# A change to a kernel

A Trainium2 kernel in raw Bass. Each change is traced through the code before it is run; then its result is given, and at the end why.

## The inputs

From the reference program:

~~~python
kernel_name = 'mk_gnn_resnorm_d1_gnn_r64_e00aa3'
~~~

The reference program's inputs, by name, type and shape:

~~~text
x: float32 [20000, 512]
src: int32 [5000]
dst: int32 [5000]
L0_gnn_Wl0: float32 [512, 512]
L0_gnn_bl0: float32 [512]
L0_gnn_Wr0: float32 [512, 512]
L0_gnn_g0: float32 [512]
L0_gnn_b0: float32 [512]
L0_gnn_Wl1: float32 [512, 512]
L0_gnn_bl1: float32 [512]
L0_gnn_Wr1: float32 [512, 512]
L0_gnn_g1: float32 [512]
L0_gnn_b1: float32 [512]
L0_gnn_Wl2: float32 [512, 512]
L0_gnn_bl2: float32 [512]
L0_gnn_Wr2: float32 [512, 512]
L0_gnn_g2: float32 [512]
L0_gnn_b2: float32 [512]
L0_gnn_a_prelu: float32 [1]
~~~

## The kernel

This version passes the check below. Parts that the changes do not touch are left out, as marked.

~~~python
from contextlib import ExitStack
import numpy as np
import concourse.bass as bass
from concourse import mybir
P = 128
ALU = mybir.AluOpType
ACT = mybir.ActivationFunctionType
F32 = mybir.dt.float32
F32R = mybir.dt.float32r
BF16 = mybir.dt.bfloat16
I32 = mybir.dt.int32
L = 3
EPS = 1e-5
FAR = 65536.0
APART = 1048576.0
EDGES = P - 1
def reach(eng, sem, count):
# ... lines 18 to 24 stand in the diff
    EP = ET * P
    NT = -(-(N + ET) // P)
    assert D == 512 and ET % 2 == 0 and NT > ET and N < 2 ** 15
    edge_units = [(t, t + 1) for t in range(0, ET, 2)]
    plain_units = [tuple(range(t, min(t + 2, NT))) for t in range(ET, NT, 2)]
    UL = len(edge_units) + len(plain_units)
    UNITS = L * UL
# ... lines 32 to 39 left out
    EDGE_AT = [l * UL + ORDER.index(tiles) for l in range(L) for tiles in edge_units]
    class Unit:
        def __init__(self, no):
            self.no = no
            self.exists = 0 <= no < UNITS
            if not self.exists:
                return
            self.l, self.pos = divmod(no, UL)
            self.tiles = ORDER[self.pos]
            self.n = len(self.tiles)
            self.edge = self.tiles[0] < ET
            self.ahead = NT * self.l + AHEAD[self.pos]
            self.upto = self.ahead + self.n
            self.r2, self.r3 = no % 2, no % 3
            self.eno = len(edge_units) * self.l + self.tiles[0] // 2
            self.ring, self.lap = self.pos % OB, self.pos // OB
            self.o_ahead, self.o_upto = self.ahead - NT * (L - 1), self.upto - NT * (L - 1)
# ... lines 57 to 63 left out
    with ExitStack() as ctx:
        def sb(name, shape, dt=F32, where=ctx):
            return where.enter_context(nc.sbuf_tensor(name, shape, dt))
        def sem(name):
            return ctx.enter_context(nc.semaphore(name))
        OB = 6
        wide = [P, KC, D]
        w_hi, w_lo = [None] * (2 * L), [None] * (2 * L)
        for w in range(2, 2 * L):
            w_hi[w], w_lo[w] = sb(f"w_hi{w}", wide, F32R), sb(f"w_lo{w}", wide, F32R)
        stage = sb("stage", wide)
        w_neg = sb("w_neg", [P, KC])
        ident = sb("ident", [P, P])
# ... lines 77 to 91 stand in the diff
        hT_lo = [sb(f"hT_lo{i}", [P, 2, KC, P], F32R) for i in range(2)]
# ... lines 93 to 106 stand in the diff
        same = [sb(f"same{i}", [P, P]) for i in range(2)]
        over = [sb(f"over{i}", [P, P]) for i in range(2)]
        sumT = [sb(f"sumT{i}", [P, KC, P]) for i in range(2)]
        sT_hi = [sb(f"sT_hi{i}", [P, KC, P], F32R) for i in range(2)]
        sT_lo = [sb(f"sT_lo{i}", [P, KC, P], F32R) for i in range(2)]
# ... lines 112 to 121 left out
        is_end = sb("is_end", [P, ET])
        apart = sb("apart", [P, ET])
        offs = sb("offs", [P, ET])
        rank = sb("rank", [P, ET])
# ... lines 126 to 132 left out
        zeros = sb("zeros", [P, ET])
# ... lines 134 to 144 left out
        edge_rows = room[0][:, 0:3 * P].bitcast(I32).rearrange("t (c p) -> t c p", c=3)
        rowf = room[0][:, 3 * P:6 * P].rearrange("t (c p) -> t c p", c=3)
        rows_out = room[0][:, 6 * P:8 * P].rearrange("t (c p) -> t c p", c=2)
        edge_no, first, run = room[1][:, 0:P], room[1][:, P:2 * P], room[1][:, 2 * P:3 * P]
        runs_ahead = sb("runs_ahead", [1, ET + 1])
        ahead_col = sb("ahead_col", [ET, 1])
        TRI, TILE_ROW, PLACE_ROW = 0, P, P + NT + 1
        EDGE_NO, SLOT_NO, DEAD = 2 * P + NT + 1, 2 * P + NT + 1 + ET, 2 * P + 2 * NT + 1 + ET
        tri = const[:, TRI:TRI + P]
# ... lines 154 to 160 left out
        o_sb = [sb(f"o_sb{i}", [P, 2, D]) for i in range(OB)]
        ps_t = ctx.enter_context(nc.psum_tensor("ps_t", [P, 2, D], F32))
        ps_z = [ctx.enter_context(nc.psum_tensor(f"ps_z{i}", [P, 2, D], F32)) for i in range(2)]
# ... lines 164 to 169 stand in the diff
        BATCHES = -(-ET // BATCH)
        KNOWN_SLOT = [EDGE_AT[BATCH // 2 * b] - 4 for b in range(BATCHES)]
        EARLY, HALF = 18, 11
        NODE_SLOT = [2 + t if t < EARLY else EDGE_AT[(t - EARLY) // 2] + 1 + t % 2 for t in range(ET)]
        PLACES = EDGE_AT[1:HALF] + [T + i for T in EDGE_AT[HALF:len(edge_units)] for i in range(3)] + [UL, UL + 1, UL + 2]
        PUT_SLOT = PLACES[:ET]
        COUNT_SLOT = 0
        COUNTS_A_SLOT = 3
        TABLE_SLOT = COUNT_SLOT + 1 + -(-ET // COUNTS_A_SLOT)
# ... lines 179 to 190 stand in the diff
        nodes_found = [sem(f"nodes_found{b}") for b in range(BATCHES)]
        slots_put, src_found, keys_known = sem("slots_put"), sem("src_found"), sem("keys_known")
        nodes_known, table_turned, table_done = sem("nodes_known"), sem("table_turned"), sem("table_done")
        x_in = [[sem(f"x_in{i}_{j}") for j in range(2)] for i in range(3)]
        h_in = [sem(f"h_in{i}") for i in range(3)]
# ... lines 196 to 211 stand in the diff
            def load_weight(w):
                if w == 1:
                    sp.wait_ge(turned, 1)
                if w > 0:
                    sp.wait_ge(w_low, KC * w)
                sp.dma_start(stage[:], wT[w].rearrange("(c p) k -> p c k", p=P)).then_inc(stage_in, 16)
            def spread(vector, count):
                return vector.rearrange("(a d) -> a d", a=1).to_broadcast([count, vector.shape[0]])
            def store_x(u):
                if u.l > 0:
                    return
                for j in range(u.n):
                    sp.wait_ge(x_in[u.r3][j], 16 * (u.no // 3 + 1))
                sp.dma_start(rows(xp_dram, u), hin[u.r3][:, 0:u.n, :]).then_inc(xp_stored[u.r3], 16)
            def load_h(u):
# ... lines 227 to 229 left out
                sp.wait_ge(turned, u.no - 2)
                sp.wait_ge(h_stored[source % 3], 16 * (source // 3 + 1))
                if u.no - 3 < UL:
                    sp.wait_ge(xp_stored[u.r3], 16 * uses(u.r3, 3, UL))
                sp.dma_start(hin[u.r3][:, 0:u.n, :], rows(h_dram[u.l - 1], u)).then_inc(h_in[u.r3], 16)
            def load_rowtab(u):
                if not u.edge:
                    return
                if u.eno == 0:
                    sp.wait_ge(rowtab_stored, 16)
# ... lines 240 to 244 left out
            def store_h(u):
                if u.l == L - 1:
                    return
                sp.wait_ge(h_done, u.no + 1)
                sp.dma_start(rows(h_dram[u.l], u), hout[u.r3][:, 0:u.n, :]).then_inc(h_stored[u.r3], 16)
            def load_residual(u):
                if u.l < L - 1:
                    return
                if u.pos == 0:
                    sp.wait_ge(z_ready, NT)
                    for r in range(3):
                        sp.wait_ge(xp_stored[r], 16 * uses(r, 3, UL))
                for j in range(2):
                    reach(sp, o_put[u.ring][j], 16 * u.lap)
                sp.dma_start(o_sb[u.ring][:, 0:u.n, :], rows(xp_dram, u)).then_inc(xr_in[u.ring], 16)
            sp.dma_start(edge_cols[:], edge_cols_in).then_inc(cols_in, 16)
            sp.dma_start(const[:], const_in).then_inc(const_in_sem, 16)
            sp.dma_start(ident[:], ident_in).then_inc(ident_in_sem, 16)
            load_weight(0)
# ... lines 264 to 273 stand in the diff
                sp.dma_start(shift[:, l, :], spread(b[l], P)).then_inc(affine_in, 16)
            sp.wait_ge(table_done, 1)
# ... lines 276 to 283 stand in the diff
                for w, at in W_SLOT.items():
                    if T == at - 4:
                        load_weight(w)
                if T == TABLE_SLOT + 2:
                    sp.wait_ge(table_done, 3)
                    sp.dma_start(slot_dram[0:P * P, :].rearrange("(t p) c -> t (p c)", p=P),
# ... lines 290 to 292 left out
        def tensor_program(pe):
# ... lines 294 to 305 left out
            def turn(u):
                if u.l == 0:
                    for j in range(u.n):
                        pe.wait_ge(x_in[u.r3][j], 16 * (u.no // 3 + 1))
                else:
                    pe.wait_ge(h_in[u.r3], 16 * (u.no // 3 + 1 - uses(u.r3, 3, UL)))
                reach(pe, low, u.no)
                for j in range(u.n):
                    for k in range(KC):
                        mm = pe.transpose(ps_t[:, j, k * P:(k + 1) * P], hin[u.r3][:, j, k * P:(k + 1) * P], ident[:])
                mm.then_inc(turned, 1)
            def sum_messages(u, j):
# ... lines 318 to 322 left out
                pe.wait_ge(m_in[j], 16 * (u.eno + 1))
                reach(pe, e_carry, 2 * u.eno + j - 1)
                for k in range(KC):
# ... lines 326 to 337 stand in the diff
                    return
                if j == 0:
# ... lines 340 to 353 stand in the diff
                if not u.edge:
                    return
# ... lines 356 to 380 stand in the diff
                    turn(ahead)
                for i in range(ET):
                    if T == COUNT_SLOT + 1 + i // COUNTS_A_SLOT:
# ... lines 384 to 396 left out
                if T == TABLE_SLOT + 1:
                    pe.wait_ge(count_read, 2)
                    turn_table([(0, P), (P, NT)])
        def scalar_program(act):
            def center(w, c):
# ... lines 402 to 409 stand in the diff
                act.wait_ge(w_mean, KC * w + c + 1)
# ... lines 411 to 420 stand in the diff
                act.wait_ge(turned, u.no + 1)
                reach(act, z_ready, Unit(u.no - 2).upto if u.no >= 2 else 0)
                nc.scalar.copy(hT_hi[u.r2][:, 0:u.n].rearrange("p j k n -> p (j k n)"),
                               ps_t[:, 0:u.n, :].rearrange("p j d -> p (j d)")).then_inc(high, 1)
# ... lines 425 to 451 stand in the diff
                act.wait_ge(e_carry, 2 * u.eno + j + 1)
                if u.eno > 0:
                    before = Unit(EDGE_AT[u.eno - 1])
                    act.wait_ge(z_ready, before.ahead + j + 1)
                nc.scalar.copy(sT_hi[j][:], sumT[j][:]).then_inc(e_high, 1)
            def sign_tile(t):
                i = ET + t
                act.wait_ge(counted, i - HB + 1)
# ... lines 460 to 520 stand in the diff
                for t in range(ET):
                    if T == COUNT_SLOT + t // COUNTS_A_SLOT:
                        if t == 0:
                            act.wait_ge(keys_known, 1)
                        sign_tile(t)
                if ahead.exists:
# ... lines 527 to 531 left out
        def gpsimd_program(pool):
            def add_diagonal(w):
                pool.wait_ge(stage_in, 16 * (w + 1))
                pool.wait_ge(ident_in_sem, 16)
                for c in range(KC):
                    diag = stage[:, c, c * P:(c + 1) * P]
                    ins = nc.gpsimd.tensor_tensor(diag, diag, ident[:], ALU.add)
                ins.then_inc(w_diag, 1)
            def gather_x(u):
# ... lines 541 to 546 left out
                for j, t in enumerate(u.tiles):
                    pool.indirect_dma_start(hin[u.r3][:, j, :], None, x,
                                            bass.IndirectOffsetOnAxis(node_get[:, t:t + 1], 0)).then_inc(x_in[u.r3][j], 16)
# ... lines 550 to 557 left out
            def gather_messages(u):
# ... lines 559 to 562 left out
                if u.l > 0 and u.tiles[0] == 0:
                    for r in range(3):
                        pool.wait_ge(h_stored[r], 16 * uses(r, 3, UL * u.l))
                reach(pool, e_summed, 2 * u.eno)
                for j, t in enumerate(u.tiles):
# ... lines 568 to 591 stand in the diff
                for j, t in enumerate(u.tiles):
                    pool.wait_ge(o_done, u.o_ahead + j + 1)
                    pool.indirect_dma_start(out, bass.IndirectOffsetOnAxis(node_put[:, t:t + 1], 0),
                                            o_sb[u.ring][:, j, :], None,
# ... lines 596 to 609 stand in the diff
                    u = Unit(T + ahead)
                    if u.exists:
                        stage_(u)
                for t in range(ET):
                    if T == NODE_SLOT[t]:
# ... lines 615 to 618 left out
                    if T == PUT_SLOT[t]:
                        if t == 0:
                            pool.wait_ge(slot_stored, 32)
                        if t % BATCH == 0:
                            pool.wait_ge(nodes_known, 2 + t // BATCH)
                        pool.indirect_dma_start(slot_dram, bass.IndirectOffsetOnAxis(node_put[:, t:t + 1], 0),
# ... lines 625 to 631 stand in the diff
            for ring in range(OB):
                for j in range(2):
                    pool.wait_ge(o_put[ring][j], 16 * len([p for p in range(ring, UL, OB) if len(ORDER[p]) > j]))
        def vector_program(dve):
            steps = [0, 0]
            def then(ins):
                steps[0] += 1
                ins.then_inc(prep, 1)
                dve.wait_ge(prep, steps[0])
            def then_row(ins):
                steps[1] += 1
                ins.then_inc(row_step, 1)
                dve.wait_ge(row_step, steps[1])
# ... lines 645 to 655 left out
            def split_weight(w, c):
                dve.wait_ge(w_high, KC * w + c + 1)
                nc.vector.scalar_tensor_tensor(w_lo[w][:, c, :], stage[:, c, :], w_neg[:, c:c + 1],
                                               w_hi[w][:, c, :].bitcast(F32), ALU.add, ALU.subtract).then_inc(w_low, 1)
            def find_edge_nodes(b):
                at = slice(BATCH * b, min(BATCH * (b + 1), ET))
                dve.wait_ge(nodes_found[b], 16 * len(range(ET)[at]))
# ... lines 663 to 665 left out
                then(nc.vector.tensor_tensor(offs[:, at], offs[:, at], fcol[:, at], ALU.add))
                then(nc.vector.tensor_scalar(node_get[:, at], offs[:, at], 0.0, float(N - 1), ALU.max, ALU.min))
                nc.vector.tensor_tensor(node_put[:, at], offs[:, at], dead_far[:, at], ALU.add).then_inc(nodes_known, 1)
            def take_low(u):
                dve.wait_ge(high, u.no + 1)
                nc.vector.tensor_tensor(hT_lo[u.r2][:, 0:u.n].rearrange("p j k n -> p (j k n)"),
# ... lines 672 to 695 stand in the diff
                dve.wait_ge(rt_in, 16 * (u.eno + 1))
                reach(dve, e_summed, 2 * u.eno)
                for j, t in enumerate(u.tiles):
                    nc.vector.scalar_tensor_tensor(over[j][:], rowtab[:, j, 0, :], dlast[:, t:t + 1], rowtab[:, j, 1, :],
                                                   ALU.is_equal, ALU.mult)
                    nc.vector.scalar_tensor_tensor(same[j][:], rowtab[:, j, 0, :], dcol[:, t:t + 1], rowtab[:, j, 1, :],
                                                   ALU.is_equal, ALU.mult).then_inc(e_same, 1)
            def carry(u, j):
# ... lines 704 to 706 left out
                if u.tiles[j] == 0:
                    nc.vector.tensor_copy(sumT[j][:].rearrange("p k n -> p (k n)"), ps_s[j][:]).then_inc(e_carry, 1)
# ... lines 709 to 713 left out
                for k in range(KC):
                    ins = nc.vector.scalar_tensor_tensor(sumT[j][:, k, :], over[j][:], sumT[1 - j][:, k, P - 1:P],
                                                         ps_s[j][:, k * P:(k + 1) * P], ALU.mult, ALU.add)
                ins.then_inc(e_carry, 1)
            def take_sum_low(u, j):
# ... lines 719 to 721 left out
                nc.vector.tensor_tensor(sT_lo[j][:], sumT[j][:], sT_hi[j][:].bitcast(F32), ALU.subtract).then_inc(e_low, 1)
            def out_sum(u):
                if u.l < L - 1:
                    return
# ... lines 726 to 739 stand in the diff
            then(nc.vector.tensor_copy(ncol[:], edge_cols[:, 1, :]))
            then(nc.vector.tensor_tensor(is_end[:], dcol[:], ncol[:], ALU.not_equal))
            dve.wait_ge(const_in_sem, 16)
            then(nc.vector.tensor_scalar(apart[:], is_end[:], -APART, APART, ALU.mult, ALU.add))
            then(nc.vector.tensor_copy(tile_row, const[:, TILE_ROW:TILE_ROW + NT + 1]))
# ... lines 745 to 754 stand in the diff
            for i in range(ET):
                split_tile(i)
            then(nc.vector.tensor_scalar(table[:], slot_no, total[:, 0:1], None, ALU.subtract))
            dve.wait_ge(counted, ET)
            then(nc.vector.tensor_tensor(table[:], table[:], count_a, ALU.add))
            steps[0] += 1
            nc.vector.tensor_tensor(table[:], table[:], count_b, ALU.subtract).then_inc(prep, 1)
# ... lines 762 to 771 left out
            nc.vector.tensor_copy(table_int[0:ET, 0, :], ps_s[0][0:ET, 0:P]).then_inc(table_done, 1)
            then(nc.vector.tensor_tensor(key[1][:], dcol[:], apart[:], ALU.add))
            split_key(1)
            then(nc.vector.tensor_scalar(key_hi[1][:], key_hi[1][:], -1.0, -0.5, ALU.mult, ALU.add))
            nc.vector.tensor_scalar(key_lo[1][:], key_lo[1][:], -1.0, 0.5, ALU.mult, ALU.add).then_inc(keys_known, 1)
            dve.wait_ge(rows_in, 16 * 3)
            then_row(nc.vector.tensor_copy(rowf, edge_rows))
            then_row(nc.vector.tensor_tensor(first, rowf[:, 0, :], rowf[:, 1, :], ALU.not_equal))
# ... lines 780 to 789 stand in the diff
            nc.vector.memset(rows_out[:, 1, P - 1:P], 1.0)
# ... lines 791 to 807 stand in the diff
                if u.exists:
                    take_sum_low(u, 0)
                    take_sum_low(u, 1)
# ... lines 811 to 827 stand in the diff
                if T == TABLE_SLOT:
                    then(nc.vector.tensor_scalar(table[:], slot_no, total[:, 0:1], float(-EP // 2), ALU.add, ALU.add))
                    dve.wait_ge(counted, 2 * ET)
                    for part_, scale in ((signs_a[:, 0:NT], -0.25), (signs_a[:, 1:NT + 1], -0.25),
# ... lines 832 to 835 left out
                if T == TABLE_SLOT + 2:
                    dve.wait_ge(table_turned, 2)
                    nc.vector.tensor_copy(table_int[:, 0, :], ps_s[0][:, 0:P]).then_inc(table_done, 1)
                    nc.vector.tensor_copy(table_int[0:NT - P, 1, :], ps_s[0][0:NT - P, P:2 * P]).then_inc(table_done, 1)
# ... lines 840 to 845 left out
def kernel(**inputs):
# ... lines 847 to 850 left out
    def given(name, array):
        array = np.ascontiguousarray(array)
        arrays[f"in_{name}"] = array
        return nc.dram_tensor(f"in_{name}", array.shape, mybir.dt.from_np(array.dtype), kind="ExternalInput").ap()
    x_in, src_in, dst_in = inputs["x"], np.asarray(inputs["src"]), np.asarray(inputs["dst"])
    N, E = x_in.shape[0], src_in.shape[0]
    ET = -(-E // EDGES)
# ... lines 858 to 865 left out
    after = np.append(dst_in[1:], np.int32(-5)).astype(np.int32)
    ahead = np.append(np.int32(-6), dst_in[:-1]).astype(np.int32)
# ... lines 868 to 871 left out
    edge_rows = np.stack([d_row, p_row, tiled(after, -2, -7)], 1)
    number = np.arange(ET * EDGES, dtype=np.float32).reshape(ET, EDGES)
    number = np.concatenate([number, number[:, -1:]], 1)
# ... lines 875 to 878 left out
    const = np.concatenate([np.triu(np.ones((P, P), np.float32), 1), same_row(np.arange(NT + 1)), same_row(np.arange(P)),
                            number.T, np.arange(NT * P, dtype=np.float32).reshape(NT, P).T, dead], 1)
    x = given("x", x_in)
    wT = []
    for l in range(L):
# ... lines 884 to 893 stand in the diff
~~~

## The check

Each version is built for the chip and then run in the instruction-level simulator with its race detector on. The run must end, and the outputs must be finite and agree with the reference within bounds. A version can fail by a data race, a semaphore race, a deadlock, NaN or inf, wrong values, a read of memory that it has not written, or a refusal by the build. The simulator fills memory that was never written with NaN and refuses most reads of bytes that still belong to an earlier tile.

## Change 1, to the kernel above

~~~diff
--- before.py
+++ after.py
@@ -18,7 +18,7 @@
     if count > 0:
         eng.wait_ge(sem, count)
 def build_program(nc, x, wT, bl, g, b, a_prelu, ident_in, const_in, edge_cols_in, edge_last_in, edge_rows_in,
-                  edge_no_in, row_select_in, out):
+                  edge_no_in, out):
     N, D = x.shape
     KC = D // P
     ET = edge_cols_in.shape[2]
@@ -77,15 +77,13 @@
         const = sb("const", [P, const_in.shape[1]])
         gain = sb("gain", [P, L, D])
         shift = sb("shift", [P, L, D])
-        bias_rows = sb("bias_rows", [P, L - 1, D])
-        bias_full = sb("bias_full", [P, D], F32R)
-        bias_raw = sb("bias_raw", [2, D])
+        bias_rows = sb("bias_rows", [P, L, D])
+        nought = sb("nought", [P, D], F32R)
         bias_neg = sb("bias_neg", [P, L])
-        row_select = sb("row_select", [2, 1])
         ones_full = sb("ones_full", [P, P], F32R)
         slope = sb("slope", [P, 1])
-        slope_less = sb("slope_less", [P, 1])
-        minus_half = sb("minus_half", [P, 2])
+        sign = sb("sign", [P, 1])
+        minus_half = sb("minus_half", [P, 4])
         eps = sb("eps", [P, 1])
         hin = [sb(f"hin{i}", [P, 2, D]) for i in range(3)]
         hT_hi = [sb(f"hT_hi{i}", [P, 2, KC, P], F32R) for i in range(2)]
@@ -93,14 +91,11 @@
         y = [sb(f"y{i}", [P, 2, D]) for i in range(2)]
         hout = [sb(f"hout{i}", [P, 2, D]) for i in range(3)]
         junk = [sb(f"junk{i}", [P, D]) for i in range(2)]
-        ssq = [sb(f"ssq{i}", [P, 2]) for i in range(2)]
-        veps = [sb(f"veps{i}", [P, 2]) for i in range(2)]
-        rstd = [sb(f"rstd{i}", [P, 2]) for i in range(2)]
+        ssq = [sb(f"ssq{i}", [P, 4]) for i in range(2)]
+        veps = [sb(f"veps{i}", [P, 4]) for i in range(2)]
+        rstd = [sb(f"rstd{i}", [P, 4]) for i in range(2)]
         osum = [sb(f"osum{i}", [P, 2]) for i in range(OB)]
-        ossq = [sb(f"ossq{i}", [P, 2]) for i in range(OB)]
         oneg = [sb(f"oneg{i}", [P, 2]) for i in range(OB)]
-        oveps = [sb(f"oveps{i}", [P, 2]) for i in range(OB)]
-        orstd = [sb(f"orstd{i}", [P, 2]) for i in range(OB)]
         omove = [sb(f"omove{i}", [P, 2]) for i in range(OB)]
         msg = [sb(f"msg{i}", [P, D]) for i in range(2)]
         rowtab = sb("rowtab", [P, 2, 2, P])
@@ -164,6 +159,8 @@
         ps_s = [ctx.enter_context(nc.psum_tensor(f"ps_s{i}", [P, D], F32)) for i in range(2)]
         count_a, count_b = ps_s[0][:, 0:NT], ps_s[1][:, 0:NT]
         signs_a, signs_b = ps_s[0][:, 0:NT + 1], ps_s[1][:, 0:NT + 1]
+        ends_ahead, ends_in_all = ps_s[0][:, 2 * P:2 * P + ET], ps_s[1][:, 2 * P:2 * P + ET]
+        last_runs, ahead_turned = ps_s[1][0:1, 3 * P:3 * P + ET], ps_s[1][0:ET, 3 * P + ET:3 * P + ET + 1]
         W_SLOT = {1: 3, 2: 24, 3: 32, 4: 40, 5: 48}
         W_DIAG = (2, 4)
         BATCH = 8
@@ -179,12 +176,16 @@
         SRC_AHEAD = 6
         assert all(NODE_SLOT[t] < KNOWN_SLOT[t // BATCH] < PUT_SLOT[t] for t in range(ET)) and TABLE_SLOT + 3 < LEAD - 1 and PUT_SLOT[0] > TABLE_SLOT + 4
         assert len(PUT_SLOT) == ET and PUT_SLOT[-1] + 2 < EDGE_AT[len(edge_units)] - SRC_AHEAD
+        def stats(T):
+            last, old = Unit(T - 1), Unit(T - 4)
+            if old.exists and old.l < L - 1:
+                old = Unit(-1)
+            return last, old, slice(0 if last.exists else 2, 4 if old.exists else 2)
         ident_in_sem, const_in_sem = sem("ident_in_sem"), sem("const_in_sem")
         cols_in, rows_in, affine_in, bias_in = sem("cols_in"), sem("rows_in"), sem("affine_in"), sem("bias_in")
-        stage_in, w_mean, w_high, w_low, w_diag = (
-            sem("stage_in"), sem("w_mean"), sem("w_high"), sem("w_low"), sem("w_diag"))
-        bias_mean, bias_moved, bias_high, bias_done = (
-            sem("bias_mean"), sem("bias_moved"), sem("bias_high"), sem("bias_done"))
+        stage_in, w_mean, w_high, w_low, w_diag, w_signed = (
+            sem("stage_in"), sem("w_mean"), sem("w_high"), sem("w_low"), sem("w_diag"), sem("w_signed"))
+        bias_mean, bias_moved, seeded, filled = sem("bias_mean"), sem("bias_moved"), sem("seeded"), sem("filled")
         ready, prep, small, row_step = sem("ready"), sem("prep"), sem("small"), sem("row_step")
         split_out, counted, count_read = sem("split_out"), sem("counted"), sem("count_read")
         rowtab_stored, node_stored, slot_stored = sem("rowtab_stored"), sem("node_stored"), sem("slot_stored")
@@ -196,16 +197,16 @@
         xp_stored = [sem(f"xp_stored{i}") for i in range(3)]
         h_stored = [sem(f"h_stored{i}") for i in range(3)]
         turned, high, low, z_ready = sem("turned"), sem("high"), sem("low"), sem("z_ready")
-        biased, squared, veps_done, rstd_done = sem("biased"), sem("squared"), sem("veps_done"), sem("rstd_done")
-        gained, shifted, parted, h_done = sem("gained"), sem("shifted"), sem("parted"), sem("h_done")
+        squared, veps_done, rstd_done = sem("squared"), sem("veps_done"), sem("rstd_done")
+        gained, shifted, h_done, affine_signed = sem("gained"), sem("shifted"), sem("h_done"), sem("affine_signed")
         rt_in = sem("rt_in")
         m_in = [sem(f"m_in{j}") for j in range(2)]
         e_same, e_summed, e_carry, e_high, e_low = (
             sem("e_same"), sem("e_summed"), sem("e_carry"), sem("e_high"), sem("e_low"))
         xr_in = [sem(f"xr_in{i}") for i in range(OB)]
         o_put = [[sem(f"o_put{i}_{j}") for j in range(2)] for i in range(OB)]
-        o_summed, o_mean, o_squared, o_veps = sem("o_summed"), sem("o_mean"), sem("o_squared"), sem("o_veps")
-        o_root, o_move, o_done = sem("o_root"), sem("o_move"), sem("o_done")
+        o_summed, o_mean, o_squared = sem("o_summed"), sem("o_mean"), sem("o_squared")
+        o_move, o_done = sem("o_move"), sem("o_done")
         def rows(dram, u):
             return dram[P * u.tiles[0]:P * (u.tiles[0] + u.n), :].rearrange("(j p) d -> p j d", p=P)
         def sync_program(sp):
@@ -264,10 +265,8 @@
             sp.dma_start(edge_rows, edge_rows_in).then_inc(rows_in, 16)
             sp.dma_start(edge_no, edge_no_in).then_inc(rows_in, 16)
             sp.dma_start(dlast[:], spread(edge_last_in, P)).then_inc(rows_in, 16)
-            for l in range(L - 1):
+            for l in range(L):
                 sp.dma_start(bias_rows[:, l, :], spread(bl[l], P)).then_inc(bias_in, 16)
-            sp.dma_start(bias_raw[:], spread(bl[L - 1], 2)).then_inc(bias_in, 16)
-            sp.dma_start(row_select[:], row_select_in).then_inc(bias_in, 16)
             sp.dma_start(slope[:], spread(a_prelu, P)).then_inc(affine_in, 16)
             for l in range(L):
                 sp.dma_start(gain[:, l, :], spread(g[l], P)).then_inc(affine_in, 16)
@@ -276,8 +275,8 @@
             sp.dma_start(node_dram.rearrange("(t p) c -> t (p c)", p=P), table_int[0:ET, 0, :]).then_inc(node_stored, 16)
             sp.wait_ge(row_step, 12)
             sp.dma_start(rowtab_dram, rows_out.rearrange("t c p -> t (c p)")).then_inc(rowtab_stored, 16)
-            for T in range(-5, UNITS + 3):
-                for stage_, ahead in ((store_x, 2), (load_h, 3), (load_residual, -1), (load_rowtab, 5), (store_h, -3)):
+            for T in range(-5, UNITS + 2):
+                for stage_, ahead in ((store_x, 2), (load_h, 3), (load_residual, -1), (load_rowtab, 5), (store_h, -2)):
                     u = Unit(T + ahead)
                     if u.exists:
                         stage_(u)
@@ -326,12 +325,11 @@
                     mm = pe.matmul(ps_s[j][:, k * P:(k + 1) * P], msg[j][:, k * P:(k + 1) * P], same[j][:],
                                    start=True, stop=True)
                 mm.then_inc(e_summed, 1)
-            def mm3(acc, a_hi, a_lo, w, start, stop):
+            def mm3(acc, a_hi, a_lo, w, stop):
                 for k in range(KC):
                     for a, ww in ((a_hi, w_hi[w]), (a_hi, w_lo[w]), (a_lo, w_hi[w])):
-                        mm = pe.matmul(acc, a[:, k, :], ww[:, k, :], start=start,
+                        mm = pe.matmul(acc, a[:, k, :], ww[:, k, :], start=False, skip_group_check=True,
                                        stop=stop and k == KC - 1 and a is a_lo)
-                        start = False
                 return mm
             def product_self(u, j):
                 if j >= u.n:
@@ -340,14 +338,8 @@
                     pe.wait_ge(low, u.no + 1)
                     if u.pos == 0:
                         pe.wait_ge(w_low, KC * (2 * u.l + 1))
-                        if u.l == L - 1:
-                            pe.wait_ge(bias_done, 1)
-                reach(pe, gained, Unit(u.no - 2).ahead + j + 1 if u.no >= 2 else 0)
-                acc = ps_z[u.r2][:, j, :]
-                own_bias = u.l == L - 1
-                if own_bias:
-                    pe.matmul(acc, ones_full[:], bias_full[:], start=True, stop=False)
-                mm = mm3(acc, hT_hi[u.r2][:, j], hT_lo[u.r2][:, j], 2 * u.l, not own_bias, not u.edge)
+                pe.wait_ge(filled, u.ahead + j + 1)
+                mm = mm3(ps_z[u.r2][:, j, :], hT_hi[u.r2][:, j], hT_lo[u.r2][:, j], 2 * u.l, not u.edge)
                 if not u.edge:
                     mm.then_inc(z_ready, 1)
             def product_mean(u, j):
@@ -356,25 +348,29 @@
                 if u.tiles[0] == 0 and j == 0:
                     pe.wait_ge(w_low, KC * (2 * u.l + 2))
                 pe.wait_ge(e_low, 2 * u.eno + j + 1)
-                mm3(ps_z[u.r2][:, j, :], sT_hi[j], sT_lo[j], 2 * u.l + 1, False, True).then_inc(z_ready, 1)
+                mm3(ps_z[u.r2][:, j, :], sT_hi[j], sT_lo[j], 2 * u.l + 1, True).then_inc(z_ready, 1)
             def turn_table(parts):
                 for j, (t0, t1) in enumerate(parts):
                     mm = pe.transpose(ps_s[0][0:t1 - t0, j * P:(j + 1) * P], table[:, t0:t1], ident[:])
                 mm.then_inc(table_turned, 1)
+            pe.wait_ge(ready, 1)
+            for acc in ps_z:
+                for j in range(2):
+                    mm = pe.matmul(acc[:, j, :], ones_full[:], nought[:], start=True, stop=True)
+            mm.then_inc(seeded, 1)
             pe.wait_ge(const_in_sem, 16)
             pe.wait_ge(ident_in_sem, 16)
             pe.wait_ge(prep, 3)
-            pe.matmul(ps_z[0][:, 0, 0:ET], tri, is_end[:], start=True, stop=True)
-            pe.wait_ge(ready, 1)
-            pe.matmul(ps_z[0][:, 1, 0:ET], ones_full[:].bitcast(F32), is_end[:], start=True, stop=True).then_inc(small, 1)
+            pe.matmul(ends_ahead, tri, is_end[:], start=True, stop=True)
+            pe.matmul(ends_in_all, ones_full[:].bitcast(F32), is_end[:], start=True, stop=True).then_inc(small, 1)
             for i in range(ET):
                 count_tile(i)
             pe.wait_ge(count_read, 1)
             turn_table([(0, ET)])
             pe.wait_ge(row_step, 4)
-            pe.transpose(ps_z[1][0:1, 0, 0:ET], run[:, P - 1:P], ident[0:ET, 0:ET]).then_inc(small, 1)
+            pe.transpose(last_runs, run[:, P - 1:P], ident[0:ET, 0:ET]).then_inc(small, 1)
             pe.wait_ge(row_step, 5)
-            pe.transpose(ps_z[1][0:ET, 1, 0:1], runs_ahead[0:1, 0:ET], ident[0:1, 0:1]).then_inc(small, 1)
+            pe.transpose(ahead_turned, runs_ahead[0:1, 0:ET], ident[0:1, 0:1]).then_inc(small, 1)
             for T in range(-1, UNITS):
                 ahead, u = Unit(T + 1), Unit(T)
                 if ahead.exists:
@@ -402,8 +398,7 @@
                 act.wait_ge(stage_in, 16 * (w + 1))
                 if w > 0:
                     act.wait_ge(squared, Unit(W_SLOT[w] + c).ahead)
-                if w in W_DIAG:
-                    act.wait_ge(w_diag, W_DIAG.index(w) + 1)
+                reach(act, w_signed, w - 1)
                 reach(act, w_low, KC * (w - 1) + c + 1)
                 nc.scalar.activation(junk[0][:], stage[:, c, :], ACT.Identity, scale=-1.0 / D,
                                      accum_out=w_neg[:, c:c + 1]).then_inc(w_mean, 1)
@@ -411,10 +406,8 @@
                 nc.scalar.activation(w_hi[w][:, c, :], stage[:, c, :], ACT.Identity,
                                      bias=w_neg[:, c:c + 1]).then_inc(w_high, 1)
             def center_bias(l):
-                rows_ = bias_rows[:, l, :] if l < L - 1 else bias_raw[:]
-                mean = bias_neg[:, l:l + 1] if l < L - 1 else bias_neg[0:2, l:l + 1]
-                nc.scalar.activation(junk[0][:] if l < L - 1 else junk[0][0:2, :], rows_, ACT.Identity, scale=-1.0 / D,
-                                     accum_out=mean).then_inc(bias_mean, 1)
+                rows_, mean = bias_rows[:, l, :], bias_neg[:, l:l + 1]
+                nc.scalar.activation(junk[0][:], rows_, ACT.Identity, scale=-1.0 / D, accum_out=mean).then_inc(bias_mean, 1)
                 act.wait_ge(bias_mean, l + 1)
                 nc.scalar.activation(rows_, rows_, ACT.Identity, bias=mean).then_inc(bias_moved, 1)
             def take_high(u):
@@ -425,27 +418,27 @@
             def square(u, j):
                 if j >= u.n:
                     return
-                if u.l < L - 1:
-                    act.wait_ge(biased, u.ahead + j + 1)
-                else:
-                    act.wait_ge(z_ready, u.ahead + j + 1)
+                act.wait_ge(z_ready, u.ahead + j + 1)
                 reach(act, veps_done, u.no - 1)
                 reach(act, squared, Unit(u.no - 1).ahead + j + 1 if u.no > 0 else 0)
                 nc.scalar.activation(junk[j][:], ps_z[u.r2][:, j, :], ACT.Square,
                                      accum_out=ssq[u.r2][:, j:j + 1]).then_inc(squared, 1)
-            def variance(u):
-                act.wait_ge(squared, u.upto)
-                reach(act, rstd_done, u.no - 1)
-                nc.scalar.activation(veps[u.r2][:, 0:u.n], ssq[u.r2][:, 0:u.n], ACT.Identity, scale=1.0 / D,
+            def variance(T):
+                last, old, at = stats(T)
+                if last.exists:
+                    act.wait_ge(squared, last.upto)
+                if old.exists:
+                    act.wait_ge(o_squared, old.o_upto)
+                reach(act, rstd_done, T - 2)
+                nc.scalar.activation(veps[(T - 1) % 2][:, at], ssq[(T - 1) % 2][:, at], ACT.Identity, scale=1.0 / D,
                                      bias=eps[:, 0:1]).then_inc(veps_done, 1)
-            def part(u):
-                act.wait_ge(shifted, u.no + 1)
-                if u.no - 3 < UL * (L - 1):
-                    reach(act, h_stored[u.r3], 16 * (u.no // 3))
-                else:
-                    act.wait_ge(o_summed, Unit(u.no - 3).o_upto)
-                nc.scalar.activation(hout[u.r3][:, 0:u.n, :], y[u.r2][:, 0:u.n, :], ACT.Relu,
-                                     scale=-1.0).then_inc(parted, 1)
+            def fill(u, j):
+                if j >= u.n:
+                    return
+                if u.no >= 2:
+                    before = Unit(u.no - 2)
+                    act.wait_ge(gained, min(before.ahead + j + 1, before.upto))
+                nc.scalar.copy(ps_z[u.r2][:, j, :], bias_rows[:, u.l, :]).then_inc(filled, 1)
             def take_sum_high(u, j):
                 if not u.edge:
                     return
@@ -460,61 +453,48 @@
                 nc.scalar.activation(tiles_above[i % HB], tile_row, ACT.Sign, bias=key_hi[1][:, t:t + 1])
                 nc.scalar.activation(places_from[i % HB], place_row, ACT.Sign,
                                      bias=key_lo[1][:, t:t + 1]).then_inc(split_out, 1)
-            def out_mean(u):
-                if u.l < L - 1:
-                    return
-                act.wait_ge(o_summed, u.o_upto)
-                nc.scalar.activation(oneg[u.ring][:, 0:u.n], osum[u.ring][:, 0:u.n], ACT.Copy,
-                                     scale=-1.0 / D).then_inc(o_mean, 1)
             def out_square(u, j):
                 if u.l < L - 1 or j >= u.n:
                     return
                 act.wait_ge(o_mean, u.pos + 1)
                 if u.pos == 0:
                     act.wait_ge(w_low, 2 * L * KC)
-                reach(act, o_veps, u.pos - 1)
+                reach(act, veps_done, u.no + 2)
                 nc.scalar.activation(stage[:, 2 * u.r2 + j, :], o_sb[u.ring][:, j, :], ACT.Square, bias=oneg[u.ring][:, j:j + 1],
-                                     accum_out=ossq[u.ring][:, j:j + 1]).then_inc(o_squared, 1)
-            def out_variance(u):
-                if u.l < L - 1:
-                    return
-                act.wait_ge(o_squared, u.o_upto)
-                nc.scalar.activation(oveps[u.ring][:, 0:u.n], ossq[u.ring][:, 0:u.n], ACT.Identity, scale=1.0 / D,
-                                     bias=eps[:, 0:1]).then_inc(o_veps, 1)
+                                     accum_out=ssq[(u.no + 3) % 2][:, 2 + j:3 + j]).then_inc(o_squared, 1)
             def out_norm(u, j):
                 if u.l < L - 1 or j >= u.n:
                     return
                 act.wait_ge(o_move, u.pos + 1)
                 nc.scalar.activation(o_sb[u.ring][:, j, :], o_sb[u.ring][:, j, :], ACT.Identity,
-                                     scale=orstd[u.ring][:, j:j + 1], bias=omove[u.ring][:, j:j + 1]).then_inc(o_done, 1)
+                                     scale=rstd[(u.no + 3) % 2][:, 2 + j:3 + j], bias=omove[u.ring][:, j:j + 1]).then_inc(o_done, 1)
             for c in range(KC):
                 center(0, c)
-            act.wait_ge(bias_in, 16 * (L + 1))
+            act.wait_ge(bias_in, 16 * L)
             for l in range(L):
                 center_bias(l)
             act.wait_ge(bias_moved, L)
-            act.wait_ge(ready, 1)
-            nc.scalar.copy(bias_full[0:2, :], bias_raw[:]).then_inc(bias_high, 1)
-            for T in range(-1, UNITS + 5):
+            act.wait_ge(seeded, 1)
+            for T in range(-1, UNITS + 4):
                 last, ahead, u = Unit(T - 1), Unit(T + 1), Unit(T)
                 if last.exists:
                     square(last, 1)
-                    variance(last)
+                if 0 < T < UNITS + 4:
+                    variance(T)
                 if ahead.exists:
                     take_high(ahead)
-                old = Unit(T - 2)
-                if old.exists:
-                    part(old)
-                old = Unit(T - 5)
+                old = Unit(T - 4)
                 if old.exists:
                     out_norm(old, 0)
                     out_norm(old, 1)
-                old = Unit(T - 4)
+                if ahead.exists:
+                    fill(ahead, 0)
+                old = Unit(T - 3)
                 if old.exists:
-                    out_mean(old)
                     out_square(old, 0)
                     out_square(old, 1)
-                    out_variance(old)
+                if ahead.exists:
+                    fill(ahead, 1)
                 for w, at in W_SLOT.items():
                     if at <= T < at + KC:
                         center(w, T - at)
@@ -568,24 +548,26 @@
                     index = edge_cols[:, 2, t:t + 1] if u.l == 0 else src_slot[:, t:t + 1]
                     pool.indirect_dma_start(msg[j][:], None, x if u.l == 0 else h_dram[u.l - 1],
                                             bass.IndirectOffsetOnAxis(index, 0)).then_inc(m_in[j], 16)
-            def root(u):
-                pool.wait_ge(veps_done, u.no + 1)
-                reach(pool, gained, Unit(u.no - 2).upto if u.no >= 2 else 0)
-                nc.gpsimd.tensor_tensor(rstd[u.r2][:, 0:u.n], veps[u.r2][:, 0:u.n], minus_half[:, 0:u.n],
+            def root(T):
+                last, old, at = stats(T)
+                pool.wait_ge(veps_done, T)
+                before, old_before, _ = stats(T - 2)
+                if before.exists:
+                    pool.wait_ge(gained, before.upto)
+                if old_before.exists:
+                    pool.wait_ge(o_done, old_before.o_upto)
+                nc.gpsimd.tensor_tensor(rstd[(T - 1) % 2][:, at], veps[(T - 1) % 2][:, at], minus_half[:, at],
                                         ALU.pow).then_inc(rstd_done, 1)
+                if old.exists:
+                    pool.wait_ge(rstd_done, T)
+                    nc.gpsimd.tensor_tensor(omove[old.ring][:, 0:old.n], oneg[old.ring][:, 0:old.n],
+                                            rstd[(T - 1) % 2][:, 2:2 + old.n], ALU.mult).then_inc(o_move, 1)
             def add_shift(u):
+                if u.no == 0:
+                    pool.wait_ge(affine_signed, 1)
                 pool.wait_ge(gained, u.upto)
                 moved = shift[:, u.l:u.l + 1, :].to_broadcast([P, u.n, D])
                 nc.gpsimd.tensor_tensor(y[u.r2][:, 0:u.n, :], y[u.r2][:, 0:u.n, :], moved, ALU.add).then_inc(shifted, 1)
-            def out_root(u):
-                if u.l < L - 1:
-                    return
-                pool.wait_ge(o_veps, u.pos + 1)
-                nc.gpsimd.tensor_tensor(orstd[u.ring][:, 0:u.n], oveps[u.ring][:, 0:u.n], minus_half[:, 0:u.n],
-                                        ALU.pow).then_inc(o_root, 1)
-                pool.wait_ge(o_root, u.pos + 1)
-                nc.gpsimd.tensor_tensor(omove[u.ring][:, 0:u.n], oneg[u.ring][:, 0:u.n], orstd[u.ring][:, 0:u.n],
-                                        ALU.mult).then_inc(o_move, 1)
             def put_out(u):
                 if u.l < L - 1:
                     return
@@ -596,14 +578,11 @@
                                             bounds_check=N - 1, oob_is_err=False).then_inc(o_put[u.ring][j], 16)
             pool.wait_ge(nodes_known, 1)
             pool.wait_ge(cols_in, 16)
-            for T in range(-3, UNITS + 7):
+            for T in range(-3, UNITS + 6):
                 last = Unit(T - 1)
-                if last.exists:
-                    root(last)
+                if 0 < T < UNITS + 4:
+                    root(T)
                 old = Unit(T - 5)
-                if old.exists:
-                    out_root(old)
-                old = Unit(T - 6)
                 if old.exists:
                     put_out(old)
                 for stage_, ahead in ((gather_x, 3), (gather_messages, 3), (find_source, SRC_AHEAD)):
@@ -625,7 +604,7 @@
                                                 slot_int[:, t:t + 1], None,
                                                 bounds_check=N - 1, oob_is_err=False).then_inc(slots_put, 16)
                 for w in W_DIAG:
-                    if T == W_SLOT[w] - 1:
+                    if T == W_SLOT[w] - 2:
                         add_diagonal(w)
                 if last.exists:
                     add_shift(last)
@@ -672,24 +651,31 @@
                                         ps_t[:, 0:u.n, :].rearrange("p j d -> p (j d)"),
                                         hT_hi[u.r2][:, 0:u.n].rearrange("p j k n -> p (j k n)").bitcast(F32),
                                         ALU.subtract).then_inc(low, 1)
-            def add_bias(u, j):
-                if u.l == L - 1 or j >= u.n:
-                    return
-                dve.wait_ge(z_ready, u.ahead + j + 1)
-                acc = ps_z[u.r2][:, j, :]
-                nc.vector.tensor_tensor(acc, acc, bias_rows[:, u.l, :], ALU.add).then_inc(biased, 1)
             def normal(u):
                 dve.wait_ge(rstd_done, u.no + 1)
                 reach(dve, h_done, u.no - 1)
                 if u.no == 0:
                     dve.wait_ge(rowtab_stored, 16)
+                    dve.wait_ge(affine_signed, 2)
                 for j in range(u.n):
                     nc.vector.scalar_tensor_tensor(y[u.r2][:, j, :], ps_z[u.r2][:, j, :], rstd[u.r2][:, j:j + 1],
                                                    gain[:, u.l, :], ALU.mult, ALU.mult).then_inc(gained, 1)
+            def sign_affine():
+                then(nc.vector.tensor_scalar(sign[:], slope[:], 1.0, -2.0, ALU.is_gt, ALU.mult))
+                then(nc.vector.tensor_scalar(sign[:], sign[:], 1.0, None, ALU.add))
+                nc.vector.tensor_scalar(shift[:], shift[:], sign[:, 0:1], None, ALU.mult).then_inc(affine_signed, 1)
+                nc.vector.tensor_scalar(gain[:], gain[:], sign[:, 0:1], None, ALU.mult).then_inc(affine_signed, 1)
+            def sign_weight(w):
+                if w in W_DIAG:
+                    dve.wait_ge(w_diag, W_DIAG.index(w) + 1)
+                dve.wait_ge(stage_in, 16 * (w + 1))
+                nc.vector.tensor_scalar(stage[:], stage[:], sign[:, 0:1], None, ALU.mult).then_inc(w_signed, 1)
             def prelu(u):
-                dve.wait_ge(parted, u.no + 1)
-                nc.vector.scalar_tensor_tensor(hout[u.r3][:, 0:u.n, :], hout[u.r3][:, 0:u.n, :], slope_less[:, 0:1],
-                                               y[u.r2][:, 0:u.n, :], ALU.mult, ALU.add).then_inc(h_done, 1)
+                dve.wait_ge(shifted, u.no + 1)
+                if u.no - 3 < UL * (L - 1):
+                    reach(dve, h_stored[u.r3], 16 * (u.no // 3))
+                nc.vector.scalar_tensor_tensor(hout[u.r3][:, 0:u.n, :], y[u.r2][:, 0:u.n, :], slope[:, 0:1],
+                                               y[u.r2][:, 0:u.n, :], ALU.mult, ALU.max).then_inc(h_done, 1)
             def compare(u):
                 if not u.edge:
                     return
@@ -726,14 +712,24 @@
                 dve.wait_ge(xr_in[u.ring], 16 * (u.lap + 1))
                 dve.wait_ge(h_done, u.no + 1)
                 for j in range(u.n):
-                    nc.vector.scalar_tensor_tensor(o_sb[u.ring][:, j, :], hout[u.r3][:, j, :], 1.0, o_sb[u.ring][:, j, :],
+                    nc.vector.scalar_tensor_tensor(o_sb[u.ring][:, j, :], hout[u.r3][:, j, :], sign[:, 0:1], o_sb[u.ring][:, j, :],
                                                    ALU.mult, ALU.add, accum_out=osum[u.ring][:, j:j + 1]).then_inc(o_summed, 1)
+            def out_mean(u):
+                if u.l < L - 1:
+                    return
+                dve.wait_ge(o_summed, u.o_upto)
+                nc.vector.tensor_scalar(oneg[u.ring][:, 0:u.n], osum[u.ring][:, 0:u.n], -1.0 / D, None,
+                                        ALU.mult).then_inc(o_mean, 1)
+            for sums in ssq:
+                nc.vector.memset(sums[:], 1.0)
+            for sums in osum:
+                nc.vector.memset(sums[:], 0.0)
             nc.vector.memset(ones_short[:], 1.0)
             nc.vector.memset(zeros[:], 0.0)
             nc.vector.memset(runs_ahead[:, 0:1], 0.0)
             nc.vector.memset(minus_half[:], -0.5)
             nc.vector.memset(eps[:], EPS)
-            nc.vector.memset(bias_full[:].bitcast(F32), 0.0)
+            nc.vector.memset(nought[:].bitcast(F32), 0.0)
             nc.vector.memset(ones_full[:].bitcast(F32), 1.0).then_inc(ready, 1)
             dve.wait_ge(cols_in, 16)
             then(nc.vector.tensor_copy(dcol[:], edge_cols[:, 0, :]))
@@ -745,10 +741,10 @@
             then(nc.vector.tensor_copy(place_row, const[:, PLACE_ROW:PLACE_ROW + P]))
             dve.wait_ge(ready, 1)
             dve.wait_ge(small, 1)
-            then(nc.vector.tensor_tensor_scan(offs[:], ps_z[0][:, 1, 0:ET], zeros[:], 0.0, ALU.add, ALU.add))
+            then(nc.vector.tensor_tensor_scan(offs[:], ends_in_all, zeros[:], 0.0, ALU.add, ALU.add))
             then(nc.vector.tensor_scalar(total[:], offs[:, ET - 1:ET], float(ET), None, ALU.add))
-            then(nc.vector.tensor_tensor(rank[:], offs[:], ps_z[0][:, 1, 0:ET], ALU.subtract))
-            then(nc.vector.tensor_tensor(rank[:], rank[:], ps_z[0][:, 0, 0:ET], ALU.add))
+            then(nc.vector.tensor_tensor(rank[:], offs[:], ends_in_all, ALU.subtract))
+            then(nc.vector.tensor_tensor(rank[:], rank[:], ends_ahead, ALU.add))
             then(nc.vector.tensor_tensor(fcol[:], dcol[:], rank[:], ALU.subtract))
             then(nc.vector.scalar_tensor_tensor(key[0][:], fcol[:], total[:, 0:1], apart[:], ALU.add, ALU.add))
             split_key(0)
@@ -780,10 +776,10 @@
             then_row(nc.vector.tensor_tensor(first, first, edge_no, ALU.mult))
             then_row(nc.vector.tensor_tensor_scan(run, first, first, 0.0, ALU.max, ALU.max))
             dve.wait_ge(small, 2)
-            then_row(nc.vector.tensor_tensor_scan(runs_ahead[:, 1:ET + 1], ps_z[1][0:1, 0, 0:ET], zeros[0:1, :],
+            then_row(nc.vector.tensor_tensor_scan(runs_ahead[:, 1:ET + 1], last_runs, zeros[0:1, :],
                                                   0.0, ALU.max, ALU.max))
             dve.wait_ge(small, 3)
-            then_row(nc.vector.tensor_copy(ahead_col[:], ps_z[1][0:ET, 1, 0:1]))
+            then_row(nc.vector.tensor_copy(ahead_col[:], ahead_turned))
             then_row(nc.vector.tensor_scalar(run, run, ahead_col[:, 0:1], -1.0, ALU.max, ALU.mult))
             then_row(nc.vector.scalar_tensor_tensor(first, edge_no, 1.0, run, ALU.add, ALU.add))
             then_row(nc.vector.reciprocal(rows_out[:, 1, :], first))
@@ -791,17 +787,11 @@
             then_row(nc.vector.tensor_tensor(run, rowf[:, 0, :], rowf[:, 2, :], ALU.not_equal))
             then_row(nc.vector.scalar_tensor_tensor(first, rowf[:, 0, :], 1.0, run, ALU.add, ALU.mult))
             then_row(nc.vector.tensor_scalar(rows_out[:, 0, :], first, -1.0, None, ALU.add))
-            dve.wait_ge(bias_high, 1)
             dve.wait_ge(affine_in, 16 * (2 * L + 1))
-            nc.vector.tensor_scalar(slope_less[:], slope[:], -1.0, 1.0, ALU.mult, ALU.add)
-            nc.vector.scalar_tensor_tensor(bias_full[0:2, :], bias_full[0:2, :].bitcast(F32), row_select[:],
-                                           bias_raw[:], ALU.mult, ALU.add).then_inc(bias_done, 1)
-            dve.wait_ge(bias_done, 1)
-            for T in range(-1, UNITS + 3):
+            sign_affine()
+            for T in range(-1, UNITS + 2):
                 last, ahead, u = Unit(T - 1), Unit(T + 1), Unit(T)
-                if last.exists:
-                    add_bias(last, 1)
-                old = Unit(T - 3)
+                old = Unit(T - 2)
                 if old.exists:
                     prelu(old)
                     out_sum(old)
@@ -811,17 +801,19 @@
                 if ahead.exists:
                     carry(ahead, 0)
                     take_low(ahead)
+                if old.exists:
+                    out_mean(old)
                 if last.exists:
                     normal(last)
                 if Unit(T + 3).exists:
                     compare(Unit(T + 3))
                 for w, at in W_SLOT.items():
+                    if T == at - 1 and w > 1:
+                        sign_weight(w)
                     if at <= T < at + KC:
                         split_weight(w, T - at)
                 if ahead.exists:
                     carry(ahead, 1)
-                if u.exists:
-                    add_bias(u, 0)
                 for b in range(BATCHES):
                     if T == KNOWN_SLOT[b]:
                         find_edge_nodes(b)
@@ -884,10 +876,9 @@
         for side in ("r", "l"):
             wT.append(given(f"W{side}T{l}", np.asarray(inputs[f"L0_gnn_W{side}{l}"]).T))
     ident = given("ident", np.eye(P, dtype=np.float32))
-    row_select = given("row_select", np.array([[0.0], [-1.0]], np.float32))
     out = nc.dram_tensor("out", x.shape, F32, kind="ExternalOutput").ap()
     build_program(nc, x, wT, per_layer("bl"), per_layer("g"), per_layer("b"), given("a_prelu", inputs["L0_gnn_a_prelu"]),
                   ident, given("const", const), given("edge_cols", edge_cols), given("edge_last", edge_last),
-                  given("edge_rows", edge_rows), given("edge_no", number), row_select, out)
+                  given("edge_rows", edge_rows), given("edge_no", number), out)
     result = run_bass_kernel_spmd(nc, [arrays], core_ids=[0])
     return result.results[0]["out"]
~~~

### Trace

**1. The hunks, in order.**
- Signature and driver: `row_select_in` removed at both ends.
- SBUF: `bias_rows` gets L layers. `bias_full` becomes `nought`. `bias_raw`, `row_select` and `slope_less` go; `sign` arrives. `ssq`, `veps`, `rstd` and `minus_half` widen to 4 columns. `ossq`, `oveps` and `orstd` go.
- PSUM views: `ends_ahead`, `ends_in_all`, `last_runs` and `ahead_turned` move from `ps_z` into `ps_s`.
- `stats(T)` is added. Semaphores `w_signed`, `seeded`, `filled`, `affine_signed` are added; `biased`, `parted`, `o_veps`, `o_root`, `bias_high`, `bias_done` go.
- Sync: L bias loads; `store_h` at -2.
- Tensor: seed matmuls; `mm3` always has `start=False`.
- Scalar: `fill` and a joint `variance(T)`; `part`, `out_mean`, `out_variance` go.
- GpSimd: joint `root(T)`; diagonal one slot earlier.
- Vector: `add_bias` goes; `sign_affine`, `sign_weight`, `out_mean` and a max-form `prelu` arrive.

**2. Space.** One 2 KiB layer of `bias_rows` replaces the 2 KiB per partition of `bias_raw`. The wider statistics add 56 B and the three removed rings free 144 B. Growth is nil.

**3. Does `start=False` add onto the bias?** The seed is `pe.matmul(acc[:, j, :], ones_full[:], nought[:], start=True, stop=True)` over all four `ps_z` banks, 128 partitions by 512 columns. The Trainium skill's PSUM page says a matmul sets the bits where it writes, and ScalarE writes neither set nor clear them. So the bias copied by `fill` is a valid seed as long as no later `start=True` touches `ps_z`. The page's warning against nonzero seeds concerns elements whose bit is clear, or a group opening with `first_mm`; neither occurs here. The printed small matmuls now go to `ps_s`, and the own-bias matmul is gone. The bits remain set.

**4. Who orders `fill`?** Units 0 and 1 rest on `act.wait_ge(seeded, 1)` before the loop. The seed waits `ready`, and the `nought` memset precedes the `ones_full` memset that increments it. Unit 2, j=0 waits `gained` >= Unit(0).ahead+1 = 1, so DVE has read that bank. ACT's own square preceded it through `squared`, `veps_done`, `rstd_done`. If the unit before has one tile, `min(..., before.upto)` caps the count. The bank's older reader, unit no-4, is earlier in `gained`. PE then waits `filled` >= u.ahead+j+1, one increment per tile in order. For unit 0 that is 1, then 2. The two j values lie in different 2 KiB banks, so ACT filling j=0 while DVE reads j=1 does not collide.

**5. Do the new `ps_s` views meet counts?** The ends occupy columns from 256, the run transposes from 384 with ET+1 more. DVE reads `ends_in_all` and `ends_ahead` in `then(...)` steps before `split_key(0)` and `split_tile`. `count_tile`'s own waits are left out, but its operands come from those tiles. `last_runs` is written after `count_read` 1 and `row_step` 4; `ahead_turned` after `row_step` 5, the scan that reads `last_runs`. Steps: copy 1, not_equal 2, mult 3, scan 4, runs_ahead 5.
Could a sign count at T=1 write `ps_s[1]` while DVE still reads `ahead_turned`? At T=0 PE runs `turn` of unit 1 with `reach(pe, low, 1)`. `low` first rises in the DVE main loop, after that read. It closes there.

**6. The joint statistics indices.** Normal unit u goes through T=u+1: buffer (T-1)%2 = u.r2, columns 0:2. Output unit u goes through T=u+4: buffer (u+3)%2, columns 2:4, matching `ssq[(u.no + 3) % 2][:, 2 + j:3 + j]` and the `rstd` read in `out_norm`. Both counters start at T=1 and rise once per T through UNITS+3, so `veps_done` T and `rstd_done` T mean slot T. For T = UNITS+1 to UNITS+3, `last` is absent and `old` is UNITS-3 to UNITS-1, giving slice 2:4; no slice is empty.
Unused columns hold 1.0 from the memset or an old sum, so `pow` sees positive values. The memset precedes `ready`, hence `seeded`.

**7. Reuse in those buffers.** `square(u)` waits `veps_done` u-1, the slot that read unit u-2. `out_square(u)` waits `veps_done` u+2, and the previous reader of that buffer is slot u+2. That slot also waited `o_squared` of u-2, which orders the scratch in `stage`. `variance(T)` waits `rstd_done` T-2. `root(T)` waits `gained` of T-3 and `o_done` of T-6, and `o_done` follows the `omove` that read the same `rstd`. The second GpSimd instruction waits `rstd_done` T first. All hold.

**8. The sign algebra.** `sign` is (slope > 1)·(-2)+1. With slope at most 1, max(a·y, y) is PReLU, negative a included. With slope above 1, gain and shift are negated, giving hout = max(-a·y, -y), minus PReLU. Weights 2 to 5 are multiplied by `sign` after the identity is added, and `out_sum` multiplies by `sign`. Bias rows enter before the norm and need none.
`affine_in` counts 2L+1 loads before `sign_affine`; `add_shift` waits `affine_signed` 1 and `normal` waits 2.

**9. Weight slots.** For w=2 at 24: load at T=20, diagonal at 22, `sign_weight` at 23, `center` from 24. DVE waits `w_diag` 1 and `stage_in` 48; ACT waits `w_signed` w-1 = 1. For w=5, `w_signed` 4, the fourth increment. The next load still waits `w_low`, which follows these.

**10. `hout`, `y` and output.** `prelu(u)` waits `shifted` and the store of u-3. In the last layer the former `o_summed` wait disappears; does DVE then overwrite `hout` early? `out_mean(u-3)` waits `o_summed` on the same engine before `prelu(u)`, which closes it. `normal(u)` has `h_done` u-1. The `oneg` ring is safe because `xr_in` follows `o_put` of the earlier lap.

**11. A cycle from the tighter slots?** ACT at T waits, in `fill`, on DVE `normal(T-1)` at T. That needs `root(T)`, which needs ACT `variance(T)`, issued earlier in the same trip. DVE `prelu(T-2)` needs GpSimd `add_shift` at T-1, which needs DVE T-1. PE at T needs `filled` from ACT T-1. `out_norm(T-4)` needs `o_move` from `root(T)`, issued at the head of GpSimd's trip.
GpSimd at T-1 also gathers messages for T+2 and waits for the previous edge unit's sum. With edge units two or more apart that sum is in PE trip T-1 or earlier, no cycle. `ORDER` is left out, so adjacent edge units cannot be excluded here.

**12. Last trips.** DVE reaches UNITS+1 for `prelu(UNITS-1)`; ACT reaches UNITS+3 for `out_norm`; GpSimd reaches UNITS+4 for `put_out`; sync reaches UNITS for `load_residual`. All drain.

**13. Operands.** Every VectorE instruction has at most one PSUM tensor input, `fill` writes 4-byte elements, and GpSimd touches only SBUF. The Trainium skill allows these.

**14. Forecast.** No fault follows from the printed lines. The riskiest new access is the ACT bias write into `ps_z`, closed by `act.wait_ge(gained, ...)` before it, `pe.wait_ge(filled, ...)` after it, and the seeded bits. The remaining doubt is a deadlock through the unseen unit order. A pass is forecast.

Verdict before the run: it passes the check (chance of passing: 83 in 100).

### Result

The version passed the check.

## Why change 1 passed

A near version deadlocked:

~~~text
DeadlockException: Deadlock detected!
simulate(): machine quiescent with 31 timeline(s) still parked — deadlock:
  core 0 I-14788: parked on SemWait { wait: SyncWait { sync_type: semaphore, id: 159, ant_name: Some("gained"), wait_mode: sem_ge_imm, wait_value: Some(158), wait_reg: None }, receive_overhead_ns: 8 }
  core 0 I-20153: parked on SemWait { wait: SyncWait { sync_type: semaphore, id: 157, ant_name: Some("veps_done"), wait_mode: sem_ge_imm, wait_value: Some(80), wait_reg: None }, receive_overhead_ns: 8 }
[cut]
~~~

From that version to this one:

~~~diff
--- before.py
+++ after.py
@@ -436,5 +436,7 @@
                 if j >= u.n:
                     return
-                reach(act, gained, Unit(u.no - 2).ahead + j + 1 if u.no >= 2 else 0)
+                if u.no >= 2:
+                    before = Unit(u.no - 2)
+                    act.wait_ge(gained, min(before.ahead + j + 1, before.upto))
                 nc.scalar.copy(ps_z[u.r2][:, j, :], bias_rows[:, u.l, :]).then_inc(filled, 1)
             def take_sum_high(u, j):
~~~

The easiest place to break was the bias copy, which waits on the unit two back. `fill(ahead, 1)` in ACT's trip T works on unit T+1 and waits on `gained` of unit T-1, which DVE's `normal` gives in its own trip T.

The near version waited for `Unit(u.no - 2).ahead + j + 1` without a cap. `plain_units` uses `min(t + 2, NT)`, so a unit may have one tile. Then j=1 asks for one count too many, and that count comes from unit T.

The message fits at T=79. ACT fills unit 80 and waits `gained` 158, so likely unit 78 starts at 156 and has one tile. Count 158 is the first tile of unit 79. `normal` of unit 79 needs `rstd_done` 80. The other printed wait, `veps_done` 80, is likely `root(80)`. Its increment is `variance(80)`, in ACT's trip 80, behind the parked `fill`. That closes the cycle.

`min(before.ahead + j + 1, before.upto)` asks for 157, which `normal` of unit 78 gives. No newer reader of that j=1 bank is skipped, since unit 78 does not use it and the earlier reader's counts are lower. The deciding rule is from the code: an engine may not wait in one trip for what its own later trip enables.

The trace in hindsight. Step 4 decided it, with step 11. Step 4 says the `min` "caps the count" when the unit before has one tile. Step 11 follows the chain from `fill` through `normal(T-1)`, `root(T)` and `variance(T)` and finds the last issued earlier in ACT's trip. It did not say that without the cap the chain runs to `variance(T+1)`, as the near version's message shows.



Steps 5 and 11 rested partly on left-out lines: `count_tile`'s waits and `ORDER`. The pass settles the open doubt in step 11 about adjacent edge units for this run's inputs in the simulator; a chip run is not run.

To carry over. When a change adds a wait counted in tiles on an earlier unit, work it out for an earlier unit with fewer tiles than the unit that waits, and check that the count is not first reached by a unit that needs the waiting engine's next trip.
